# A change to a kernel

A Trainium2 kernel in raw Bass. Each change is traced through the code before it is run; then its result is given, and at the end why.

## The inputs

From the reference program:

~~~python
kernel_name = 'mk_hybrid_d1_jaxref_r8_8fa387'
~~~

The reference program's inputs, by name, type and shape:

~~~text
L0_attn_a_x: float32 [32, 256, 128]
L0_attn_a_Wq: float32 [128, 128]
L0_attn_a_bq: float32 [128]
L0_attn_a_Wk: float32 [128, 128]
L0_attn_a_bk: float32 [128]
L0_attn_a_Wv: float32 [128, 128]
L0_attn_a_bv: float32 [128]
L0_attn_a_Wa: float32 [128, 1]
L0_attn_a_ba: float32 [1]
L0_attn_a_Wb: float32 [128, 1]
L0_attn_a_bb: float32 [1]
L0_attn_a_Wg: float32 [128, 128]
L0_attn_a_bg: float32 [128]
L0_attn_a_Wo: float32 [128, 128]
L0_attn_a_bo: float32 [128]
L0_attn_b_W_in: float32 [128, 772]
L0_attn_b_conv_w: float32 [512, 4]
L0_attn_b_conv_b: float32 [512]
L0_attn_b_dt_bias: float32 [4]
L0_attn_b_A_log: float32 [4]
L0_attn_b_D: float32 [4]
L0_attn_b_norm_w: float32 [256]
L0_attn_b_W_out: float32 [256, 128]
L0_ffn_w_gate: int32 [384, 128]
L0_ffn_w_up: int32 [384, 128]
L0_ffn_w_down: int32 [128, 384]
~~~

## The kernel

This version passes the check below. Parts that the changes do not touch are left out, as marked.

~~~python
import concourse.bass as bass
from concourse import mybir
from contextlib import ExitStack
BATCH, SEQ, DIM = 32, 256, 128
HIDDEN = 384
HEADS, HEAD_DIM, STATE = 4, 64, 128
INNER = HEADS * HEAD_DIM
TAPS = 4
CHUNK = 32
PROJ = 2 * INNER + 2 * STATE + HEADS
P = 128
TILES = BATCH * SEQ // P
GROUP_TILES = 4
GROUP = GROUP_TILES * P
STREAMS = 2
PAIRS = TILES // (GROUP_TILES * STREAMS)
# ... lines 17 to 19 left out
TRI = SEQ + P
# ... lines 21 to 24 left out
LEVELS = (4, 5)
LAG_INV, LAG_END = 2, 3
# ... lines 27 to 33 stand in the diff
TINY = 2.0 ** -12
SPLIT = 1.5 * 2.0 ** 15
FLOOR = -88.0
# ... lines 37 to 39 left out
ACT_TILES = 2
# ... lines 41 to 45 left out
DEQUANT = 1.0 / 127.0
# ... lines 47 to 59 left out
    at, is_from, is_to = c, r < DATA_ROWS, (r >= DATA_ROWS) & (r < 2 * DATA_ROWS)
# ... lines 61 to 76 left out
def build(nc, x_in, Wq, bq, Wk, bk, Wv, bv, Wa, ba, Wb, bb, Wg, bg, Wo, bo,
# ... lines 78 to 83 left out
    with ctx:
        def sb(name, shape, dt=f32):
            return ctx.enter_context(nc.sbuf_tensor(name, shape, dt))
        def sem(name):
            return ctx.enter_context(nc.semaphore(name))
        def upto(n, u):
            return STREAMS * (n - 1) + u + 1
# ... lines 91 to 102 left out
        half_neg = sb("half_neg", [P, STREAMS * GROUP_TILES])
        eps_cols = sb("eps_cols", [P, STREAMS * GROUP_TILES])
# ... lines 105 to 111 left out
        win_sb = sb("win_sb", [P, PROJ])
# ... lines 113 to 118 left out
        dtb_row = sb("dtb_row", [P, HEADS])
        alog_row = sb("alog_row", [P, HEADS])
        aexp_row = sb("aexp_row", [P, HEADS])
# ... lines 122 to 132 left out
        U = range(STREAMS)
        stats = [sb(f"stats{u}", [P, GROUP_TILES, 6]) for u in U]
        mv = [sb(f"mv{u}", [P, GROUP_TILES, 2]) for u in U]
        carrier = [sb(f"carrier{u}", [P, 1]) for u in U]
# ... lines 137 to 143 stand in the diff
        ff = [sb(f"ff{u}", [P, 2 * FF_BLOCKS, GROUP]) for u in U]
        silu_g = [ff[u][:, 0:FF_BLOCKS, :] for u in U]
        xh, xl = ([sb(f"{n}{u}", [P, GROUP], f16) for u in U] for n in ("xh", "xl"))
        hidT = [ff[u][:, FF_BLOCKS:, :] for u in U]
# ... lines 148 to 185 left out
        DT = GROUP_TILES * HEADS
        QCOLS = QUAD * DT
# ... lines 188 to 190 left out
        z_dt, dt_dt = ([sb(f"dt_{n}{k}", [P, QCOLS]) for k in range(2)] for n in ("z", "dt"))
# ... lines 192 to 195 left out
        csum, dstep, coarse0, coarse, fine, Dhi, Dlo, rest = row_tmp
        clamped = rest
        pieces = sb("pieces", [QROWS, PIECES, SEQ], f16)
        pieces_dram = [nc.dram_tensor(f"pieces_dram{k}", [PIECES, QROWS, SEQ], f16).ap() for k in range(2)]
        bank = [[ctx.enter_context(nc.psum_tensor(f"bank{u}_{k}", [P, GROUP], f32)) for k in range(4)]
# ... lines 201 to 203 left out
        conv_bank, mid_bank, step_bank, y_bank = bank[0][0:2], bank[0][2:4], bank[1][0:2], bank[1][2:4]
# ... lines 205 to 208 left out
        consts_set, ff_float, ffT_mm, ffT_done, aexp_done, prep_done = (
            sem("consts_set"), sem("ff_float"), sem("ffT_mm"), sem("ffT_done"), sem("aexp_done"), sem("prep_done"))
        stats_done, mv_done, var_done, rstd_done, shift_done, xn_done, tr_done, xnT_done, x_done = (
# ... lines 212 to 231 left out
        conv_mm, z_mm, xtok_mm, cb_mm, hy_mm, E_mm, dt_mm, conv_init, tap_done, xbc_done, sz_done, xt_done, cb_done = (
# ... lines 233 to 235 left out
        hgam_done, score_done, ydt_done, yT_done, ysq_done, ysum_done, z_done = (
            pace(n) for n in ("hgam_done", "score_done", "ydt_done", "yT_done", "ysq_done", "ysum_done", "z_done"))
        chain_step, diff_step, split_step, e_done, dAT_mm, rows_set, pieces_out = (
            sem(n) for n in ("chain_step", "diff_step", "split_step", "e_done", "dAT_mm", "rows_set", "pieces_out"))
# ... lines 240 to 242 left out
        xh_done, xl_done, gate_mm, up_mm, silu_done, hid_done, hh_done, hl_done, xn_rest = ([sem(f"{n}{u}") for u in U] for n in (
# ... lines 244 to 249 left out
        def cols(k):
            return slice(k * P, (k + 1) * P)
# ... lines 252 to 260 left out
        GROUPS = PAIRS * STREAMS
# ... lines 262 to 265 left out
        def done(n):
            return max(n + 1, 0)
        def past(n):
            return done(n)
# ... lines 270 to 291 left out
        def nth(n):
            return n + 1
# ... lines 294 to 305 left out
        def ssd_ln(h):
            g = h + LN_LEAD
            if LN_LEAD <= g < GROUPS:
                return 2 * GROUPS + g, g % XNT_SETS
            return (2 * GROUPS + g, g - GROUPS) if GROUPS <= g < GROUPS + STREAMS else None
        def ssd_half(h):
# ... lines 312 to 318 stand in the diff
        def quad_cols(g):
# ... lines 320 to 325 stand in the diff
            return ap[:, j * GROUP:(j + 1) * GROUP]
        def tile_at(p, u, t):
            return x_all[:, p % PAIRS * PAIR_COLS + u * GROUP + t * P:p % PAIRS * PAIR_COLS + u * GROUP + (t + 1) * P]
# ... lines 329 to 332 left out
        DT_AT, DA_AT, CSUM_AT, SUM_AT, CHAIN, DIFFS, SPLITS = 15, 16, 17, 19, 19, 6, 6
# ... lines 334 to 465 left out
        def _(pool):
# ... lines 467 to 470 left out
            def ln_rstd_of(n, k):
                u = k % STREAMS
                pool.wait_ge(mv_done, done(n))
                nc.gpsimd.tensor_tensor(var_eps[u][:, :], mv[u][:, :, 1], eps_cols[:, 0:GROUP_TILES], ALU.add).then_inc(var_done, 1)
                pool.wait_ge(var_done, done(n))
                pool.wait_ge(xn_done, done(n - 2))
                nc.gpsimd.tensor_tensor(rstd[u][:, :], var_eps[u][:, :], half_neg[:, 0:GROUP_TILES], ALU.pow).then_inc(rstd_done, 1)
# ... lines 478 to 522 left out
            def ahead(h):
# ... lines 524 to 527 left out
                    pool.wait_ge(second_x_in, 16)
                    pool.wait_ge(third_x_in, 16 * 2)
# ... lines 530 to 563 stand in the diff
                for batch in range(BATCHES):
                    diagonal = cb[g % 2][:, batch * TRI:(batch + 1) * TRI].rearrange("p (s c) -> p s c", c=P)[:, 0:3:2, :]
# ... lines 566 to 568 left out
            def score_of(g, h):
                pool.wait_ge(hgam_done, done(decay_at(g, h, 0)))
                pool.wait_ge(causal_done, done(g))
                pool.wait_ge(hy_mm, past(INNER_BLOCKS * (g - 1) + h // 2))
                nc.gpsimd.tensor_tensor(score[h], cb[g % 2], hgam[h], ALU.mult).then_inc(score_done, 1)
# ... lines 574 to 577 left out
            def diffs(q):
                def turn(n, ins):
                    ins.then_inc(diff_step, 1)
                    if n < DIFFS:
                        pool.wait_ge(diff_step, DIFFS * q + n)
                of_chunk = csum.rearrange("r (c t) -> r c t", t=CHUNK)
                step_of_chunk = dstep.rearrange("r (c t) -> r c t", t=CHUNK)
# ... lines 585 to 592 left out
            def split_sums(q):
                def turn(n, ins):
                    ins.then_inc(split_step, 1)
                    if n < SPLITS:
                        pool.wait_ge(split_step, SPLITS * q + n)
# ... lines 598 to 605 left out
            def space_half(b, e, f, x, turn, d, diff_q, split_q):
# ... lines 607 to 616 left out
                if f is not None:
                    pool.wait_ge(ms_done, done(f))
                    pool.wait_ge(x_done, past(2 * GROUPS + f - 2))
                    nc.gpsimd.tensor_tensor(rms[f % 2], ms[f % 2], half_neg[:, 0:GROUP_TILES], ALU.pow).then_inc(rms_done, 1)
# ... lines 621 to 623 left out
                if diff_q is not None:
                    diffs(diff_q)
                if split_q is not None:
# ... lines 627 to 634 stand in the diff
        @block.scalar
        def _(act):
            def feature_major(k, u, src):
                act.wait_ge(tr_done, upto(k + 1, u))
                nc.scalar.activation(xnT[u][:, :], bank[u][src][:, :], ACT.Copy).then_inc(xnT_done, 1)
            def feature_major_of(n, k, src=end_bank[1]):
                act.wait_ge(tr_done, done(n))
                nc.scalar.activation(xnT[k][:, :], src[:, :], ACT.Copy).then_inc(xnT_done, 1)
            def normalise_of(n, k):
                u = k % STREAMS
                act.wait_ge(shift_done, done(n))
                act.wait_ge(tr_done, done(n - 2))
                for t in range(GROUP_TILES):
                    last = nc.scalar.activation(xn[u][:, cols(t)], x_all[:, n % GROUPS * GROUP + t * P:n % GROUPS * GROUP + (t + 1) * P],
                                                ACT.Identity, scale=rstd[u][:, t:t + 1], bias=shift[u][:, t:t + 1])
                last.then_inc(xn_done, 1)
# ... lines 651 to 692 left out
            def ahead(h):
# ... lines 694 to 702 left out
                if h == GROUPS - SETS:
# ... lines 704 to 719 stand in the diff
                def next_x(u, i):
                    k = (2 * run + 1) * PAIRS + i + 1
                    act.wait_ge(up_mm[u], nth(FF_BLOCKS * (i + 1 + PAIRS * run)))
# ... lines 723 to 725 left out
                def ffn_half(u, i, prev):
                    n = FF_BLOCKS * (i + PAIRS * run)
                    def gate(j):
                        act.wait_ge(gate_mm[u], nth(n + j + 1))
                        act.wait_ge(hid_done[u], nth(n))
                        nc.scalar.activation(silu_g[u][:, j, :], bank[u][(1, 3, 1)[j]][:, :], ACT.Silu,
                                             scale=DEQUANT).then_inc(silu_done[u], 1)
                    def high_hidden(j):
                        act.wait_ge(hid_done[u], nth(n + j + 1))
                        nc.scalar.activation(of_block(hh[u], j), hidT[u][:, j, :], ACT.Copy).then_inc(hh_done[u], 1)
                    gate(0)
                    if prev is not None:
# ... lines 738 to 744 stand in the diff
                    high_x((2 * run + 1) * PAIRS, 0, u)
# ... lines 746 to 752 left out
            def exp_of_quad(q):
                act.wait_ge(chain_step, CHAIN * q + 1)
                nc.scalar.activation(e_dt[:, :], nabs_dt[:, :], ACT.Exp).then_inc(e_done, 1)
            def first_tap(b, r):
                act.wait_ge(conv_mm, done(CONV_BLOCKS * b + r))
                if r < INNER_BLOCKS:
                    act.wait_ge(ydt_done, past(INNER_BLOCKS * (b - 2) + r))
                nc.scalar.activation(xbc[r][b % 2], conv_bank[r % 2][:, :], ACT.Identity,
                                     scale=convw_sb[:, r, TAPS - 1:TAPS],
                                     bias=convb_sb[:, r:r + 1]).then_inc(conv_init, 1)
# ... lines 763 to 783 left out
            def space_half(b, e, f, x, turn, d, exp_q):
# ... lines 785 to 799 left out
                if e is not None:
                    decay_of(e, 0, 0)
# ... lines 802 to 807 stand in the diff
                    decay_of(e, 1, 0)
                if b is not None and e != 0:
                    first_tap(b, 1)
# ... lines 811 to 813 left out
                if x is not None:
                    normalise_of(*x)
                if b is not None:
                    first_tap(b, 2)
# ... lines 818 to 859 stand in the diff
            def stats_at(n, k):
                u = k % STREAMS
                if n >= GROUPS:
                    dve.wait_ge(x_done, done(n - GROUPS))
                for t in range(GROUP_TILES):
                    last = nc.vector.bn_stats(stats[u][:, t, :], x_all[:, n % GROUPS * GROUP + t * P:n % GROUPS * GROUP + (t + 1) * P])
                last.then_inc(stats_done, 1)
                dve.wait_ge(stats_done, done(n))
                nc.vector.memset(carrier[u][:, :], 0.0)
                for t in range(GROUP_TILES):
                    last = nc.vector.bn_aggr(mv[u][:, t, :], stats[u][:, t, :])
                last.then_inc(mv_done, 1)
            def shift_at(n, k):
                u = k % STREAMS
                dve.wait_ge(rstd_done, done(n))
                nc.vector.scalar_tensor_tensor(shift[u][:, :], mv[u][:, :, 0], -1.0, rstd[u][:, :],
                                               ALU.mult, ALU.mult).then_inc(shift_done, 1)
# ... lines 877 to 997 left out
            def ahead(h):
# ... lines 999 to 1006 left out
                if h == GROUPS:
# ... lines 1008 to 1012 left out
                    nc.vector.scalar_tensor_tensor(widest[:, :], wmin[:, :], -1.0, wmax[:, :], ALU.mult, ALU.max).then_inc(widest_step, 1)
                if h == GROUPS + LAG_END - 1:
                    dve.wait_ge(widest_mm, 1)
                    nc.vector.tensor_reduce(widest_all[:, :], inv_bank[0][:, 0:P], AX.X, ALU.max).then_inc(widest_step, 1)
# ... lines 1017 to 1039 stand in the diff
                    nc.vector.tensor_tensor(xl[u][:, :], full[:, :], xh[u][:, :], ALU.subtract).then_inc(xl_done[u], 1)
                def add_residual(u, i):
                    dve.wait_ge(down_mm, upto(i + PAIRS * run + 1, u))
                    nc.vector.scalar_tensor_tensor(x_all[:, group_cols(i, u)], bank[u][3][:, :], DEQUANT,
                                                   x_all[:, group_cols(i, u)], ALU.mult, ALU.add).then_inc(x_done, 1)
                def ffn_half(u, i, prev):
                    n = FF_BLOCKS * (i + PAIRS * run)
                    def hidden(j):
                        dve.wait_ge(silu_done[u], nth(n + j + 1))
                        dve.wait_ge(up_mm[u], nth(n + j + 1))
                        dve.wait_ge(down_mm, max(upto(i + PAIRS * run, u), 0))
                        nc.vector.scalar_tensor_tensor(hidT[u][:, j, :], bank[u][(2, 0, 2)[j]][:, :], DEQUANT,
# ... lines 1052 to 1069 stand in the diff
                for i in range(PAIRS - 1):
                    ffn_half(1, i, i)
# ... lines 1072 to 1075 left out
            def weights_ready():
                dve.wait_ge(later_in, 16 * LATER_DMAS)
# ... lines 1078 to 1091 stand in the diff
                for t in range(GROUP_TILES):
                    xs = x_all[:, e * GROUP + t * P:e * GROUP + (t + 1) * P]
                    last = nc.vector.scalar_tensor_tensor(xs, y_bank[0][:, cols(t)], rms[e % 2][:, t:t + 1], xs,
                                                          ALU.mult, ALU.add)
                last.then_inc(x_done, 1)
            def with_bias(d):
# ... lines 1098 to 1104 stand in the diff
                return at + 1
            def prior(q, at):
                dve.wait_ge(chain_step, CHAIN * q + at)
            def softplus_begin(q):
                z = z_dt[q % 2]
                dve.wait_ge(z_done, done(QUAD * (q + 1) - 1))
                at = chained(q, 0, nc.vector.scalar_tensor_tensor(nabs_dt[:, :], z[:, :], -1.0, z[:, :], ALU.mult, ALU.min))
                chained(q, at, nc.vector.tensor_scalar(relu_dt[:, :], z[:, :], 0.0, None, ALU.max))
            def softplus_middle(q):
# ... lines 1114 to 1119 left out
                at = chained(q, at, nc.vector.tensor_tensor(w_dt[:, :], e_dt[:, :], rec_dt[:, :], ALU.mult))
                prior(q, at)
                at = chained(q, at, nc.vector.tensor_tensor(w2_dt[:, :], w_dt[:, :], w_dt[:, :], ALU.mult))
                prior(q, at)
                at = chained(q, at, nc.vector.tensor_scalar(acc_dt[:, :], w2_dt[:, :], 1.0 / 15, None, ALU.mult))
            def softplus_series(q, first, last):
                at = 7 + first
                for c in SERIES[first:last]:
                    prior(q, at)
                    at = chained(q, at, nc.vector.scalar_tensor_tensor(acc_dt[:, :], acc_dt[:, :], c, w2_dt[:, :],
                                                                       ALU.add, ALU.mult))
            def softplus_end(q):
                at = 13
                prior(q, at)
                at = chained(q, at, nc.vector.scalar_tensor_tensor(acc_dt[:, :], acc_dt[:, :], 1.0, w_dt[:, :], ALU.add, ALU.mult))
                prior(q, at)
                at = chained(q, at, nc.vector.scalar_tensor_tensor(dt_dt[q % 2][:, :], acc_dt[:, :], 2.0, relu_dt[:, :],
# ... lines 1137 to 1139 left out
                at = chained(q, at, nc.vector.tensor_tensor(
# ... lines 1141 to 1144 left out
            def chunk_sums(q):
                dve.wait_ge(dAT_mm, q + 1)
                if q > 0:
                    dve.wait_ge(diff_step, DIFFS * q)
                for c in range(2):
# ... lines 1150 to 1170 stand in the diff
                if q > 0:
                    dve.wait_ge(split_step, SPLITS * q)
                at = CSUM_AT
                at = chained(q, at, nc.vector.tensor_tensor_scan(Dhi, every, coarse, 0.0, ALU.mult, ALU.add))
                at = chained(q, at, nc.vector.tensor_tensor_scan(Dlo, every, fine, 0.0, ALU.mult, ALU.add))
                assert at == SUM_AT
            def split_first():
                def turn(n, ins):
                    ins.then_inc(split_step, 1)
                    if n < SPLITS:
                        dve.wait_ge(split_step, n)
# ... lines 1182 to 1188 left out
            def taps(b, r):
                src_of = conv_bank[r % 2][:, :].rearrange("p (b t) -> p b t", t=SEQ)
                acc_of = xbc[r][b % 2].rearrange("p (b t) -> p b t", t=SEQ)
                for s in range(1, TAPS):
                    if s == 1:
                        dve.wait_ge(conv_init, done(CONV_BLOCKS * b + r))
                    else:
                        dve.wait_ge(tap_done, done(tap_at(b, r, s - 1)))
                    nc.vector.scalar_tensor_tensor(acc_of[:, :, s:SEQ], src_of[:, :, 0:SEQ - s], convw_sb[:, r, TAPS - 1 - s:TAPS - s],
                                                   acc_of[:, :, s:SEQ], ALU.mult, ALU.add).then_inc(tap_done, 1)
            def skip(e, r):
                dve.wait_ge(hy_mm, done(INNER_BLOCKS * e + r))
                dve.wait_ge(out_mm, past(e - 2))
                nc.vector.scalar_tensor_tensor(yT[r][e % 2], xbc[r][e % 2], skip_col[:, r:r + 1], y_bank[r][:, :],
                                               ALU.mult, ALU.add).then_inc(ydt_done, 1)
            def times_dt(b, r):
                dve.wait_ge(xtok_mm, done(token_at(b, r)))
                dve.wait_ge(hy_mm, past(INNER_BLOCKS * (b - 2) + r))
                dve.wait_ge(chain_step, CHAIN * (b // QUAD) + DT_AT)
                by_head = "p (t h c) -> p t h c"
                dt = dt_dt[b // QUAD % 2][:, quad_cols(b)].rearrange("p (t h) -> p t h", h=HEADS)[:, :, 2 * r:2 * r + 2]
                nc.vector.tensor_tensor(
                    xt[b % 2].rearrange(by_head, t=GROUP_TILES, h=HEADS)[:, :, 2 * r:2 * r + 2, :],
# ... lines 1212 to 1226 stand in the diff
                    running_sums(sums_q)
                if b is not None:
                    taps(b, 0)
# ... lines 1230 to 1233 left out
                if f is not None:
                    dve.wait_ge(ms_mm, done(f))
                    dve.wait_ge(rms_done, past(f - 2))
                    nc.vector.tensor_scalar(ms[f % 2], y_bank[1][:, 0:GROUP_TILES], 1.0 / INNER, RMS_EPS,
                                            ALU.mult, ALU.add).then_inc(ms_done, 1)
                if e is not None:
# ... lines 1240 to 1299 stand in the diff
            mm = nc.tensor.matmul
            def transposes(k, u, dst):
                pe.wait_ge(xn_done, upto(k + 1, u))
                for t in range(GROUP_TILES):
                    last = nc.tensor.transpose(bank[u][dst][:, cols(t)], xn[u][:, cols(t)], ident)
                last.then_inc(tr_done, 1)
# ... lines 1306 to 1308 left out
            def transposes_of(n, k, to=end_bank[1]):
                pe.wait_ge(xn_done, done(n))
                for t in range(GROUP_TILES):
                    last = nc.tensor.transpose(to[:, cols(t)], xn[k % 2][:, cols(t)], ident)
                last.then_inc(tr_done, 1)
# ... lines 1314 to 1451 left out
            def ahead(h):
# ... lines 1453 to 1455 left out
                if h == GROUPS + LAG_END - 1:
                    pe.wait_ge(ff_float, 1)
                    pe.wait_ge(g_done, done(GROUPS - 1))
                    for n in range(3):
                        for k in range(FF_BLOCKS):
                            last = nc.tensor.transpose(begin_bank[n][:, cols(k)], ff_raw[:, n, cols(k)], ident)
                        last.then_inc(ffT_mm, 1)
# ... lines 1463 to 1468 stand in the diff
                    it = phase * PAIRS + i
                    n = FF_BLOCKS * (i + PAIRS * run)
# ... lines 1471 to 1475 left out
                    if j == 0:
                        pe.wait_ge(xl_done[u], x_parts(run, i, u))
                        pe.wait_ge(silu_done[u], nth(n))
# ... lines 1479 to 1499 left out
                def ffn_half(u, i, prev):
                    gate_up(u, i, 0)
                    gate_up(u, i, 1)
                    if prev is not None:
# ... lines 1504 to 1516 stand in the diff
                    pe.wait_ge(x_done, upto((2 * run + 1) * PAIRS, u))
                fits = pe.value_load(narrow[0:1, 0:1], min_val=0, max_val=1)
                with pe.If(fits > 0):
                    ffn_of(run, True)
                with pe.Else():
                    ffn_of(run, False)
            pe.wait_ge(narrow_set, 1)
            pe.wait_ge(ffT_done, 6)
# ... lines 1525 to 1539 stand in the diff
                    last = nc.tensor.transpose(mid_bank[1][0:QROWS, cols(c)], dA_dt[:, c * QROWS:(c + 1) * QROWS], ident)
                last.then_inc(dAT_mm, 1)
            def conv(b, r):
                if r < 2:
                    pe.wait_ge(tap_done, past(tap_at(b - 1, r + 2, TAPS - 1)))
                else:
                    pe.wait_ge(tap_done, done(tap_at(b, r - 2, TAPS - 1)))
                mm(conv_bank[r % 2][:, :], win_sb[:, INNER + r * P:INNER + (r + 1) * P], xnT[b % XNT_SETS][:, :],
                   start=True, stop=True).then_inc(conv_mm, 1)
            def gate(g, r):
                mm(mid_bank[r][:, :], win_sb[:, cols(r)], xnT[g % XNT_SETS][:, :], start=True, stop=True).then_inc(z_mm, 1)
            def quad_landed(e):
                landed_rows = 16 * STRIPS * (e // QUAD // 2 + 1)
                pe.wait_ge(to_in[e // QUAD % 2], landed_rows)
                pe.wait_ge(from_in[e // QUAD % 2][e % QUAD], landed_rows)
            def log_decay(e, h, batch):
                j, side = e % QUAD, e // QUAD % 2
                to = step_bank[batch]
                at = batch * HEADS + h
                pe.wait_ge(hgam_done, past(decay_at(e, h, batch) - BATCHES))
                mm(to[:, 0:TRI], from_slab[side][j][:, at * P:(at + 1) * P], to_rows[side][:, at * TRI:(at + 1) * TRI],
                   start=True, stop=True).then_inc(E_mm, 1)
# ... lines 1562 to 1583 left out
            def space_half(b, e, f, x, turn, d, rows_q):
# ... lines 1585 to 1610 left out
                if d is not None:
                    if e is not None:
                        pe.wait_ge(xt_done, done(token_at(e, 1)))
                    of_token(d)
                if rows_q is not None:
                    pe.wait_ge(xt_done, done(token_at(e, 1)))
# ... lines 1617 to 1628 stand in the diff
                    elif d is not None:
                        pe.wait_ge(z_done, done(d))
                    products(e, 1)
                    if turn is not None:
# ... lines 1633 to 1638 stand in the diff
                    pe.wait_ge(ysum_done, done(f))
                    pe.wait_ge(ydt_done, done(INNER_BLOCKS * f + 1))
                    for t in range(GROUP_TILES):
                        last = mm(y_bank[1][:, t:t + 1], ysq[0][f % 2][:, cols(t)], ones_col[:, :], start=True, stop=True)
                    last.then_inc(ms_mm, 1)
                if b is not None:
                    if e is not None:
                        pe.wait_ge(cb_done, done(turned_pair(e, 1)))
                    else:
                        pe.wait_ge(z_done, done(d))
# ... lines 1649 to 1658 left out
                if f is not None:
                    pe.wait_ge(yT_done, done(INNER_BLOCKS * f + 1))
                    for t in range(GROUP_TILES):
                        for r in range(INNER_BLOCKS):
                            last = mm(y_bank[0][:, cols(t)], yT[r][f % 2][:, cols(t)], wout_sb[:, r, :],
                                      start=(r == 0), stop=(r == INNER_BLOCKS - 1))
                    last.then_inc(out_mm, 1)
# ... lines 1666 to 1697 stand in the diff
            for h in range(1, SSD_HALVES):
                space_half(*ssd_half(h), quad_at(h, 2))
            ffn(1)
# ... lines 1701 to 1722 left out
~~~

## The check

Each version is built for the chip and then run in the instruction-level simulator with its race detector on. The run must end, and the outputs must be finite and agree with the reference within bounds. A version can fail by a data race, a semaphore race, a deadlock, NaN or inf, wrong values, a read of memory that it has not written, or a refusal by the build. The simulator fills memory that was never written with NaN and refuses most reads of bytes that still belong to an earlier tile. The race detector takes semaphore waits and drains, with what follows from them, as order. Queue order serves between TensorE's matmuls and transposes, except in the row-tile case below; on another engine it does not order a compute instruction's write after an earlier compute instruction's read, whatever the distance. It also counts as data races, when nothing orders them, two engines on one PSUM bank and 32-partition quadrant, reads included; two matmuls from different row tiles of one tiling mode into one bank and quadrant; and two Pool instructions in which different Q7 cores both read or both write the same 16 partitions, the cores being counted from each operand's start partition. A wait on an engine's compute instruction covers its earlier compute instructions. Most reads of SBUF or PSUM bytes last written under another tensor's name are refused, padding included.

## Change 1, to the kernel above

~~~diff
--- before.py
+++ after.py
@@ -27,7 +27,8 @@
 KAB = P + 2
 XNT_SETS = 8
 QUAD = 4
-LN_LEAD, DT_LEAD = 8, 7
+LN_LEAD, DT_LEAD = 7, 6
+PAIRS_AHEAD = 3
 PIECES = 3
 STRIPS = 2
 DATA_ROWS = QUAD * STRIPS * PIECES
@@ -137,7 +138,8 @@
         var_eps = [sb(f"var_eps{u}", [P, GROUP_TILES]) for u in U]
         rstd = [sb(f"rstd{u}", [P, GROUP_TILES]) for u in U]
         shift = [sb(f"shift{u}", [P, GROUP_TILES]) for u in U]
-        pair_mv, pair_var = sb("pair_mv", [P, STREAMS * GROUP_TILES, 2]), sb("pair_var", [P, STREAMS * GROUP_TILES])
+        pair_var = sb("pair_var", [P, STREAMS * GROUP_TILES])
+        pair_mv = [sb(f"pair_mv{k}", [P, STREAMS * GROUP_TILES, 2]) for k in range(2)]
         pair_rstd, pair_shift = ([sb(f"{n}{k}", [P, STREAMS * GROUP_TILES]) for k in range(2)] for n in ("pair_rstd", "pair_shift"))
         xn = [sb(f"xn{u}", [P, GROUP]) for u in U]
         xnT = [sb(f"xnT{k}", [P, GROUP]) for k in range(XNT_SETS)]
@@ -312,7 +314,8 @@
             return ssd_group(h), ssd_group(h - 1), ssd_group(h - 2), ssd_ln(h), ssd_ln(h - 1), \
                 ssd_group(h + DT_LEAD) if h <= GROUPS - DT_LEAD else None
         SSD_HALVES = GROUPS + 2
-        dt_psum = slice(TRI, TRI + DT)
+        def dt_psum(d):
+            return slice(TRI + d % QUAD * DT, TRI + (d % QUAD + 1) * DT)
         def quad_at(h, stage):
             q, left = divmod(h - stage + QUAD, QUAD)
             return q if left == 0 and 1 <= q < GROUPS // QUAD else None
@@ -320,6 +323,10 @@
             return slice(g % QUAD * DT, (g % QUAD + 1) * DT)
         def x_parts(run, i, u):
             return nth(run * PAIRS + i + 1)
+        def last_pair(run):
+            return PAIRS + (run == 0)
+        def pairs_before(run):
+            return (PAIRS + PAIRS_AHEAD) * run
         def pair_n(run, p):
             return STREAMS * ((2 * run + 1) * PAIRS + p)
         def of_block(ap, j):
@@ -530,34 +537,34 @@
                 if h == LAG_END + SETS:
                     pool.wait_ge(rest_x_in, 16 * (PAIRS - 4))
             in_order(attention_half, ahead)
+            def pair_ln(run, p):
+                n = pair_n(run, p)
+                pool.wait_ge(mv_done, done(n + 1))
+                nc.gpsimd.tensor_tensor(pair_var[:, :], pair_mv[p % 2][:, :, 1], eps_cols[:, :], ALU.add).then_inc(var_done, STREAMS)
+                pool.wait_ge(var_done, done(n + 1))
+                pool.wait_ge(xn_done, done(n - 3))
+                nc.gpsimd.tensor_tensor(pair_rstd[p % 2][:, :], pair_var[:, :], half_neg[:, :], ALU.pow).then_inc(rstd_done, STREAMS)
+            def normalise_rest(run, p, u):
+                n = pair_n(run, p)
+                pool.wait_ge(shift_done, done(n + 1))
+                pool.wait_ge(tr_done, done(n + u - 2))
+                for t in range(ACT_TILES, GROUP_TILES):
+                    at = u * GROUP_TILES + t
+                    last = nc.gpsimd.tensor_scalar(xn[u][:, cols(t)], tile_at(p, u, t), pair_rstd[p % 2][:, at:at + 1],
+                                                   pair_shift[p % 2][:, at:at + 1], ALU.mult, ALU.add)
+                last.then_inc(xn_rest[u], 1)
             def ffn(run):
-                def pair_ln(p):
-                    n = pair_n(run, p)
-                    pool.wait_ge(mv_done, done(n + 1))
-                    nc.gpsimd.tensor_tensor(pair_var[:, :], pair_mv[:, :, 1], eps_cols[:, :], ALU.add).then_inc(var_done, STREAMS)
-                    pool.wait_ge(var_done, done(n + 1))
-                    pool.wait_ge(xn_done, done(n - 3))
-                    nc.gpsimd.tensor_tensor(pair_rstd[p % 2][:, :], pair_var[:, :], half_neg[:, :], ALU.pow).then_inc(rstd_done, STREAMS)
-                def normalise_rest(p, u):
-                    n = pair_n(run, p)
-                    pool.wait_ge(shift_done, done(n + 1))
-                    pool.wait_ge(tr_done, done(n + u - 2))
-                    for t in range(ACT_TILES, GROUP_TILES):
-                        at = u * GROUP_TILES + t
-                        last = nc.gpsimd.tensor_scalar(xn[u][:, cols(t)], tile_at(p, u, t), pair_rstd[p % 2][:, at:at + 1],
-                                                       pair_shift[p % 2][:, at:at + 1], ALU.mult, ALU.add)
-                    last.then_inc(xn_rest[u], 1)
                 def low_hidden(i, u, j):
                     pool.wait_ge(hh_done[u], nth(SPLIT_BLOCKS * (i + PAIRS * run) + j + 1))
                     nc.gpsimd.tensor_tensor(of_block(hl[u], j), hidT[u][:, j, :], of_block(hh[u], j), ALU.subtract).then_inc(hl_done[u], 1)
-                pair_ln(1)
+                pair_ln(run, 1)
                 for i in range(PAIRS):
                     for u in U:
-                        normalise_rest(i + 1, u)
+                        normalise_rest(run, i + 1, u)
                         for j in range(SPLIT_BLOCKS):
                             low_hidden(i, u, j)
-                    if i + 2 <= PAIRS:
-                        pair_ln(i + 2)
+                    if i + 2 <= last_pair(run):
+                        pair_ln(run, i + 2)
             ffn(0)
             def causal_products(g):
                 pool.wait_ge(cb_done, done(turned_pair(g, 0)))
@@ -627,8 +634,12 @@
                     split_sums(split_q)
                 if e is not None:
                     gated_y(e, 0)
-            for g in range(2, LN_LEAD + 1):
-                ln_rstd_of(2 * GROUPS + g, g)
+            for p in range(1, 1 + PAIRS_AHEAD):
+                for u in U:
+                    normalise_rest(0, PAIRS + p, u)
+                if p < PAIRS_AHEAD:
+                    pair_ln(0, PAIRS + p + 1)
+            diffs(0)
             for h in range(1, SSD_HALVES):
                 space_half(*ssd_half(h), quad_at(h, 2), quad_at(h, 3))
             ffn(1)
@@ -704,16 +715,16 @@
                     act.wait_ge(later_in, 16 * LATER_DMAS)
                     nc.scalar.activation(ff_raw[:, :, :], ff_int[:, :, :], ACT.Copy).then_inc(ff_float, 1)
             in_order(attention_half, ahead)
+            def normalise_some(run, p, u):
+                n = pair_n(run, p)
+                act.wait_ge(shift_done, done(n + 1))
+                act.wait_ge(tr_done, done(n + u - 2))
+                for t in range(ACT_TILES):
+                    at = u * GROUP_TILES + t
+                    last = nc.scalar.activation(xn[u][:, cols(t)], tile_at(p, u, t), ACT.Identity,
+                                                scale=pair_rstd[p % 2][:, at:at + 1], bias=pair_shift[p % 2][:, at:at + 1])
+                last.then_inc(xn_done, 1)
             def ffn(run):
-                def normalise(p, u):
-                    n = pair_n(run, p)
-                    act.wait_ge(shift_done, done(n + 1))
-                    act.wait_ge(tr_done, done(n + u - 2))
-                    for t in range(ACT_TILES):
-                        at = u * GROUP_TILES + t
-                        last = nc.scalar.activation(xn[u][:, cols(t)], tile_at(p, u, t), ACT.Identity,
-                                                    scale=pair_rstd[p % 2][:, at:at + 1], bias=pair_shift[p % 2][:, at:at + 1])
-                    last.then_inc(xn_done, 1)
                 def high_x(k, i, u):
                     act.wait_ge(xnT_done, upto(k + 1, u))
                     nc.scalar.activation(xh[u][:, :], xnT[u][:, :], ACT.Copy).then_inc(xh_done[u], 1)
@@ -738,7 +749,7 @@
                         next_x(1 - u, prev)
                     gate(1)
                     high_hidden(0)
-                    normalise(i + 1, u)
+                    normalise_some(run, i + 1, u)
                     high_hidden(1)
                     gate(2)
                 for u in U:
@@ -802,6 +813,8 @@
                     decay_of(e, 1, 1)
                 if b is not None and e != 0:
                     first_tap(b, 0)
+                if exp_q is not None:
+                    exp_of_quad(exp_q)
                 if e is not None:
                     products_out(e, 1)
                     products_out(e, 0)
@@ -818,42 +831,35 @@
                 if e is not None:
                     decay_of(e, 3, 1)
                     decay_of(e, 3, 0)
-                if exp_q is not None:
-                    exp_of_quad(exp_q)
                 if b is not None:
                     silu_z(b, 1)
                     first_tap(b, 3)
                     silu_x(b, 1)
                     silu_z(b, 0)
-            def normalise_ahead(g):
-                normalise_of(2 * GROUPS + g, g)
+            def normalise_ahead(p):
+                for u in U:
+                    normalise_some(0, PAIRS + p, u)
             def feature_major_ahead(g):
-                feature_major_of(2 * GROUPS + g, g, mid_bank[0])
-            normalise_ahead(2)
-            normalise_ahead(3)
-            first_tap(0, 0)
+                feature_major_of(2 * GROUPS + g, g, (mid_bank, step_bank)[g % 2][0])
+            nc.scalar.activation(aexp_row[:, :], alog_row[:, :], ACT.Exp).then_inc(aexp_done, 1)
+            normalise_ahead(1)
             feature_major_ahead(2)
             feature_major_ahead(3)
-            normalise_ahead(4)
+            first_tap(0, 0)
+            normalise_ahead(2)
+            exp_of_quad(0)
+            feature_major_ahead(4)
+            feature_major_ahead(5)
             first_tap(0, 1)
-            nc.scalar.activation(aexp_row[:, :], alog_row[:, :], ACT.Exp).then_inc(aexp_done, 1)
-            feature_major_ahead(4)
-            exp_of_quad(0)
-            normalise_ahead(5)
-            feature_major_ahead(5)
+            normalise_ahead(3)
+            feature_major_ahead(6)
             first_tap(0, 2)
-            normalise_ahead(6)
-            feature_major_ahead(6)
-            normalise_ahead(7)
-            feature_major_ahead(7)
             first_tap(0, 3)
-            normalise_ahead(8)
-            exp_of_quad(1)
             silu_z(0, 1)
             silu_x(0, 1)
             silu_z(0, 0)
             for h in range(1, SSD_HALVES):
-                space_half(*ssd_half(h), quad_at(h, 0))
+                space_half(*ssd_half(h), quad_at(h, 1))
             ffn(1)
         @block.vector
         def _(dve):
@@ -1017,23 +1023,23 @@
                     dve.wait_ge(widest_step, 4)
                     nc.vector.tensor_scalar(narrow[:, :], widest_all[:, :], NARROW, None, ALU.is_le).then_inc(narrow_set, 1)
             in_order(attention_half, ahead)
+            def pair_stats(run, p, u):
+                n = pair_n(run, p) + u
+                dve.wait_ge(x_done, done(n - GROUPS))
+                for t in range(GROUP_TILES):
+                    last = nc.vector.bn_stats(stats[u][:, t, :], tile_at(p, u, t))
+                last.then_inc(stats_done, 1)
+                dve.wait_ge(stats_done, done(n))
+                nc.vector.memset(carrier[u][:, :], 0.0)
+                for t in range(GROUP_TILES):
+                    last = nc.vector.bn_aggr(pair_mv[p % 2][:, u * GROUP_TILES + t, :], stats[u][:, t, :])
+                last.then_inc(mv_done, 1)
+            def pair_shifts(run, p):
+                dve.wait_ge(rstd_done, done(pair_n(run, p) + 1))
+                nc.vector.scalar_tensor_tensor(pair_shift[p % 2][:, :], pair_mv[p % 2][:, :, 0], -1.0, pair_rstd[p % 2][:, :],
+                                               ALU.mult, ALU.mult).then_inc(shift_done, STREAMS)
             def ffn(run, meanwhile, at_end):
                 phase = 2 * run + 1
-                def pair_stats(p, u):
-                    n = pair_n(run, p) + u
-                    dve.wait_ge(x_done, done(n - GROUPS))
-                    for t in range(GROUP_TILES):
-                        last = nc.vector.bn_stats(stats[u][:, t, :], tile_at(p, u, t))
-                    last.then_inc(stats_done, 1)
-                    dve.wait_ge(stats_done, done(n))
-                    nc.vector.memset(carrier[u][:, :], 0.0)
-                    for t in range(GROUP_TILES):
-                        last = nc.vector.bn_aggr(pair_mv[:, u * GROUP_TILES + t, :], stats[u][:, t, :])
-                    last.then_inc(mv_done, 1)
-                def pair_shifts(p):
-                    dve.wait_ge(rstd_done, done(pair_n(run, p) + 1))
-                    nc.vector.scalar_tensor_tensor(pair_shift[p % 2][:, :], pair_mv[:, :, 0], -1.0, pair_rstd[p % 2][:, :],
-                                                   ALU.mult, ALU.mult).then_inc(shift_done, STREAMS)
                 def low_x(i, u):
                     dve.wait_ge(xh_done[u], x_parts(run, i, u))
                     full = xnT[u] if i == 0 else bank[u][0]
@@ -1052,18 +1058,18 @@
                                                        silu_g[u][:, j, :], ALU.mult, ALU.mult).then_inc(hid_done[u], 1)
                     hidden(0)
                     if u == 0:
-                        pair_shifts(i + 1)
+                        pair_shifts(run, i + 1)
                         low_x(i, 1)
                     elif i + 1 < PAIRS:
                         low_x(i + 1, 0)
                     hidden(1)
-                    if i + 2 <= PAIRS:
-                        pair_stats(i + 2, u)
+                    if i + 2 <= last_pair(run):
+                        pair_stats(run, i + 2, u)
                     if prev is not None:
                         add_residual(1 - u, prev)
                     hidden(2)
                 for u in U:
-                    pair_stats(1, u)
+                    pair_stats(run, 1, u)
                 low_x(0, 0)
                 meanwhile()
                 ffn_half(0, 0, None)
@@ -1078,14 +1084,15 @@
                 for k in range(INNER_BLOCKS):
                     nc.vector.tensor_scalar(wout_sb[:, k, :], wout_raw[:, k, :], normw_col[:, k:k + 1], None,
                                             ALU.mult).then_inc(prep_done, 1)
-            def stats_ahead(g):
-                stats_at(2 * GROUPS + g, g)
-            def shift_ahead(g):
-                shift_at(2 * GROUPS + g, g)
-            def first_stats():
-                stats_ahead(2)
-                stats_ahead(3)
-            ffn(0, weights_ready, first_stats)
+            def stats_ahead(p, u):
+                pair_stats(0, PAIRS + p, u)
+            def shifts_ahead(p):
+                pair_shifts(0, PAIRS + p)
+            def next_statistics():
+                stats_ahead(2, 0)
+                shifts_ahead(1)
+                stats_ahead(2, 1)
+            ffn(0, weights_ready, next_statistics)
             def add_residual(e):
                 dve.wait_ge(out_mm, done(e))
                 dve.wait_ge(rms_done, done(e))
@@ -1098,7 +1105,7 @@
                 dve.wait_ge(dt_mm, done(d))
                 nc.vector.tensor_tensor(
                     z_dt[d // QUAD % 2][:, quad_cols(d)].rearrange("p (t h) -> p t h", h=HEADS),
-                    mid_bank[1][:, dt_psum].rearrange("p (t h) -> p t h", h=HEADS),
+                    mid_bank[1][:, dt_psum(d)].rearrange("p (t h) -> p t h", h=HEADS),
                     dtb_row[:, :].unsqueeze(1).broadcast_to([P, GROUP_TILES, HEADS]), ALU.add).then_inc(z_done, 1)
             def chained(q, at, ins):
                 ins.then_inc(chain_step, 1)
@@ -1150,21 +1157,6 @@
                     last = nc.vector.tensor_tensor_scan(csum[:, cols(c)], keep[0:QROWS, :], mid_bank[1][0:QROWS, cols(c)], 0.0,
                                                         ALU.mult, ALU.add)
                 last.then_inc(chain_step, 1)
-            def diffs_first():
-                def turn(n, ins):
-                    ins.then_inc(diff_step, 1)
-                    if n < DIFFS:
-                        dve.wait_ge(diff_step, n)
-                of_chunk = csum.rearrange("r (c t) -> r c t", t=CHUNK)
-                step_of_chunk = dstep.rearrange("r (c t) -> r c t", t=CHUNK)
-                prior(0, CSUM_AT)
-                turn(1, nc.vector.tensor_tensor(step_of_chunk[:, :, 1:CHUNK], of_chunk[:, :, 1:CHUNK],
-                                                of_chunk[:, :, 0:CHUNK - 1], ALU.subtract))
-                turn(2, nc.vector.tensor_copy(step_of_chunk[:, :, 0:1], of_chunk[:, :, 0:1]))
-                turn(3, nc.vector.tensor_scalar(coarse0, dstep, FLOOR, SPLIT, ALU.max, ALU.add))
-                turn(4, nc.vector.tensor_scalar(coarse, coarse0, SPLIT, None, ALU.subtract))
-                turn(5, nc.vector.tensor_scalar(clamped, dstep, FLOOR, None, ALU.max))
-                turn(6, nc.vector.tensor_tensor(fine, clamped, coarse, ALU.subtract))
             def running_sums(q):
                 every = ones_col[0:QROWS, :].broadcast_to([QROWS, SEQ])
                 dve.wait_ge(diff_step, DIFFS * (q + 1))
@@ -1212,15 +1204,13 @@
                     mid_bank[r][:, :].rearrange(by_head, t=GROUP_TILES, h=2),
                     dt.unsqueeze(3).broadcast_to([P, GROUP_TILES, 2, HEAD_DIM]), ALU.mult).then_inc(xt_done, 1)
             def space_half(b, e, f, x, turn, d, quads):
-                begin_q, series_q, chunk_q, sums_q = quads
+                begin_q, chunk_q, sums_q = quads
                 if x is not None:
                     stats_at(*x)
                 if d is not None:
                     with_bias(d)
                 if begin_q is not None:
                     softplus_begin(begin_q)
-                if series_q is not None:
-                    softplus_series(series_q, 0, 3)
                 if chunk_q is not None:
                     chunk_sums(chunk_q)
                 if sums_q is not None:
@@ -1240,60 +1230,49 @@
                     times_dt(e, 0)
                 if b is not None:
                     taps(b, 2)
+                if begin_q is not None:
+                    softplus_middle(begin_q)
+                    softplus_series(begin_q, 0, 3)
                 if f is not None:
                     add_residual(f)
                 if b is not None:
                     taps(b, 3)
                 if begin_q is not None:
-                    softplus_middle(begin_q)
-                if series_q is not None:
-                    softplus_series(series_q, 3, 6)
-                    softplus_end(series_q)
+                    softplus_series(begin_q, 3, 6)
+                    softplus_end(begin_q)
                 if e is not None:
                     skip(e, 0)
                     skip(e, 1)
                 if b is not None:
                     times_dt(b, 1)
             with_bias(0)
-            shift_ahead(2)
-            shift_ahead(3)
-            stats_ahead(4)
             with_bias(1)
-            taps(0, 0)
-            stats_ahead(5)
+            stats_ahead(3, 0)
+            shifts_ahead(2)
+            stats_ahead(3, 1)
             with_bias(2)
-            shift_ahead(4)
             with_bias(3)
             softplus_begin(0)
-            shift_ahead(5)
-            taps(0, 1)
-            softplus_middle(0)
-            softplus_series(0, 0, 6)
             dve.wait_ge(aexp_done, 1)
             nc.vector.tensor_scalar(aneg_row[:, :], aexp_row[:, :], -1.0, None, ALU.mult).then_inc(prep_done, 1)
             dve.wait_ge(prep_done, INNER_BLOCKS + 1)
+            softplus_middle(0)
+            softplus_series(0, 0, 6)
             softplus_end(0)
-            stats_ahead(6)
+            shifts_ahead(3)
             chunk_sums(0)
-            diffs_first()
+            taps(0, 0)
+            with_bias(4)
+            with_bias(5)
+            taps(0, 1)
             running_sums(0)
             split_first()
-            shift_ahead(6)
-            stats_ahead(7)
             taps(0, 2)
-            shift_ahead(7)
-            stats_ahead(8)
-            with_bias(4)
-            with_bias(5)
-            shift_ahead(8)
+            with_bias(6)
             taps(0, 3)
-            with_bias(6)
-            with_bias(7)
-            softplus_begin(1)
             times_dt(0, 1)
-            softplus_middle(1)
             for h in range(1, SSD_HALVES):
-                space_half(*ssd_half(h), [quad_at(h, stage) for stage in range(QUAD)])
+                space_half(*ssd_half(h), [quad_at(h, stage) for stage in range(1, QUAD)])
             ffn(1, lambda: None, lambda: None)
         @block.tensor
         def _(pe):
@@ -1463,6 +1442,16 @@
                     pe.wait_ge(widest_step, 3)
                     nc.tensor.transpose(inv_bank[0][:, 0:P], widest[:, 0:1].broadcast_to([P, P]), ident).then_inc(widest_mm, 1)
             in_order(attention_half, ahead)
+            def of_token(d):
+                pe.wait_ge(xnT_done, done(2 * GROUPS + d))
+                pe.wait_ge(z_done, past(d - QUAD))
+                if d == 0:
+                    pe.wait_ge(x_done, upto(2 * PAIRS, 0))
+                for t in range(GROUP_TILES):
+                    at = dt_psum(d).start + t * HEADS
+                    last = mm(mid_bank[1][:, at:at + HEADS], xnT[d % XNT_SETS][:, cols(t)], win_sb[:, PROJ - HEADS:PROJ],
+                              start=True, stop=True)
+                last.then_inc(dt_mm, 1)
             def ffn_of(run, exact16):
                 phase = 2 * run + 1
                 def gate_up(u, i, j):
@@ -1504,13 +1493,15 @@
                         down(1 - u, prev)
                     gate_up(u, i, 2)
                     pe.wait_ge(hid_done[u], nth(FF_BLOCKS * (i + PAIRS * run) + 2))
-                    pe.wait_ge(xn_rest[u], nth(i + PAIRS * run + 1))
+                    pe.wait_ge(xn_rest[u], nth(i + pairs_before(run) + 1))
                     transposes(phase * PAIRS + i + 1, u, 0)
                 ffn_half(0, 0, None)
                 with pe.Fori(0, PAIRS - 1) as i:
                     ffn_half(1, i, i)
                     ffn_half(0, i + 1, i)
                 ffn_half(1, PAIRS - 1, PAIRS - 1)
+                if run == 0:
+                    of_token(0)
                 down(1, PAIRS - 1)
             def ffn(run):
                 for u in U:
@@ -1525,15 +1516,6 @@
             pe.wait_ge(consts_set, 3)
             pe.wait_ge(later_in, 16 * LATER_DMAS)
             ffn(0)
-            pe.wait_ge(x_done, upto(2 * PAIRS, 0))
-            def of_token(d):
-                pe.wait_ge(xnT_done, done(2 * GROUPS + d))
-                pe.wait_ge(z_done, past(d - 1))
-                for t in range(GROUP_TILES):
-                    at = TRI + t * HEADS
-                    last = mm(mid_bank[1][:, at:at + HEADS], xnT[d % XNT_SETS][:, cols(t)], win_sb[:, PROJ - HEADS:PROJ],
-                              start=True, stop=True)
-                last.then_inc(dt_mm, 1)
             def steps_to_rows(q):
                 pe.wait_ge(chain_step, CHAIN * q + DA_AT)
                 for c in range(2):
@@ -1617,12 +1599,9 @@
                     if d is not None:
                         pe.wait_ge(z_done, done(d))
                     steps_to_rows(rows_q)
-                if e == 0:
-                    quad_landed(e)
-                    log_decay(e, 0, 1)
-                    log_decay(e, 0, 0)
-                if e is not None:
-                    log_decay(e, 1, 1)
+                if e is not None:
+                    if e > 0:
+                        log_decay(e, 1, 1)
                     pe.wait_ge(xt_done, done(token_at(e, 1)))
                     if rows_q is not None:
                         pe.wait_ge(chain_step, CHAIN * rows_q + CSUM_AT)
@@ -1633,6 +1612,11 @@
                         pe.wait_ge(xnT_done, done(turn[0]))
                     pe.wait_ge(sz_done, done(turned_pair(e, 0)))
                     products(e, 0)
+                    if e == 0:
+                        quad_landed(e)
+                        log_decay(e, 0, 1)
+                        log_decay(e, 0, 0)
+                        log_decay(e, 1, 1)
                     log_decay(e, 1, 0)
                     log_decay(e, 2, 1)
                 if f is not None:
@@ -1666,32 +1650,30 @@
                 if b is not None:
                     conv(b, 3)
             def turn_ahead(g):
-                if g > 2:
-                    pe.wait_ge(xnT_done, done(2 * GROUPS + g - 1))
-                transposes_of(2 * GROUPS + g, g, mid_bank[0])
-            of_token(0)
+                pe.wait_ge(xn_rest[g % STREAMS], nth(PAIRS + g // STREAMS))
+                if g >= 2 * STREAMS:
+                    pe.wait_ge(xnT_done, done(2 * GROUPS + g - STREAMS))
+                transposes_of(2 * GROUPS + g, g, (mid_bank, step_bank)[g % 2][0])
             of_token(1)
-            conv(0, 0)
             turn_ahead(2)
             turn_ahead(3)
             of_token(2)
             of_token(3)
-            conv(0, 1)
+            conv(0, 0)
             turn_ahead(4)
             turn_ahead(5)
-            pe.wait_ge(z_done, done(QUAD - 1))
-            steps_to_rows(0)
-            conv(0, 2)
-            turn_ahead(6)
-            pe.wait_ge(chain_step, CSUM_AT)
+            conv(0, 1)
             of_token(4)
             of_token(5)
+            steps_to_rows(0)
+            turn_ahead(6)
+            conv(0, 2)
+            of_token(6)
             conv(0, 3)
-            turn_ahead(7)
-            of_token(6)
-            of_token(7)
+            pe.wait_ge(chain_step, CSUM_AT)
             pe.wait_ge(z_done, done(DT_LEAD))
             gate(0, 1)
+            pe.wait_ge(xn_rest[1], nth(PAIRS + PAIRS_AHEAD))
             pe.wait_ge(xnT_done, done(2 * GROUPS + LN_LEAD - 1))
             pe.wait_ge(x_done, upto(2 * PAIRS, 1))
             pe.wait_ge(prep_done, INNER_BLOCKS + 1)
~~~

### Trace

1. Hunks in order.
 - Constants: LN_LEAD 8→7, DT_LEAD 7→6, new PAIRS_AHEAD=3.
 - `pair_mv` becomes two buffers; `pair_var` stays single.
 - `dt_psum(d)`: columns 384+16·(d%4) of `mid_bank[1]`, four slots instead of one.
 - New `last_pair` and `pairs_before`.
 - Pool: `pair_ln` and `normalise_rest` are hoisted; pairs 9 to 11 replace `ln_rstd_of`; `diffs(0)` moves to Pool.
 - Act: `normalise_some` is hoisted; `exp_of_quad` moves; the ahead schedule is rewritten, with turns read from `mid_bank[0]` and `step_bank[0]`.
 - DVE: `pair_stats` and `pair_shifts` are hoisted; `next_statistics` is new; `diffs_first` is removed; softplus for a quad runs in one half; the prologue is reordered.
 - PE: `of_token` is hoisted, its wait goes from `past(d - 1)` to `past(d - QUAD)`, and `of_token(0)` enters `ffn_of`. The `xn_rest` count, `log_decay` for e=0, `turn_ahead` and the prologue order all change.

2. Counts. TILES = 64, PAIRS = 8, GROUPS = 16. `pair_n(0, 8+p)` = 32+2p, so pairs 9, 10 and 11 are groups 34 to 39, or g = 2 to 7. `ssd_ln(1)` gives g = 8, and `ssd_ln(0)` gives g = 7 as the turn of half 1. `turn_ahead` covers 2 to 6. No group is skipped or repeated.

3. `xn_rest` values. `nth(n)` returns n+1, and `act.wait_ge(hid_done[u], nth(n))` with n=0 precedes the first `hidden(0)`, so these counters evidently start at 1 (the setting line is left out). Pool adds 8 in ffn(0) and 3 ahead. `turn_ahead(2)` asks nth(9), which is nine increments: eight plus pair 9. The wait before the loop asks nth(11), which is 8+3. Run 1 starts from `pairs_before(1)` = 11. The numbers agree.

4. Do `pair_mv` and `stats` get overwritten under a reader? Pair 10 writes `pair_mv[0]`, last read by `pair_shifts` of pair 8 on DVE and `pair_ln` of pair 8 on Pool. The DVE shift waited for `rstd_done`, which follows Pool's read. DVE's own read is covered by `dve.wait_ge(stats_done, done(n))`, a wait on a later DVE instruction, before `bn_aggr`. `stats[0]` of pair 10 is written after pair 9, u=1 waited `stats_done` 36, which covers `bn_aggr` of (9,0). Ordered.

5. Pair 9 reuses `pair_rstd[1]` and `pair_shift[1]`. `pair_ln(0, 9)` waits `xn_done` 32, so Act has finished pair 7, and its own `var_done` wait covers Pool's reads. `pair_shifts` then waits `rstd_done`. `xn[u]` is rewritten after `tr_done` done(n+u-2), for instance 33 for group 34. These hold.

6. Can the new prologue deadlock? PE: token 1, turns 2 and 3, tokens 2 and 3, conv 0, turns 4 and 5, conv 1, tokens 4 and 5, `steps_to_rows(0)`, turn 6, conv 2, token 6, conv 3. Act's `exp_of_quad(0)` needs `softplus_begin(0)`, hence z 0 to 3, all from tokens ahead of anything it blocks. Turn 4 needs `shifts_ahead(2)`, which DVE issues after `with_bias(1)`. Conv 2 needs `taps(0, 0)`, which follows `chunk_sums(0)`, fed by `steps_to_rows(0)` earlier on PE. Turn 6 needs `normalise_ahead(3)`, after `first_tap(0, 1)`, after conv 1. No cycle appears in the printed lines.

7. `of_token(0)` inside `ffn_of` writes bank[0][3], which is `mid_bank[1]`. It waits `x_done` upto(16,0) = 31, the residual of group 30, the last reader of that bank in stream 0. DVE's `add_residual(0, 7)` needs only `down(0, 7)`, issued earlier on PE. `xnT_done` 33 comes from Act's `next_x(0, 7)`, whose printed wait is on `up_mm[0]`. No hang, and no old reader remains.

8. Does `of_token(1)` now meet `with_bias(0)`? Token 0 fills columns 384 to 399 and increments `dt_mm` to 1. DVE then runs `with_bias(0)`, which reads `mid_bank[1][:, dt_psum(d)]` on all 128 partitions. Token 1 fills columns 400 to 415 of the same bank on all 128 partitions. Its waits are `xnT_done` done(33) = 34 and `z_done` past(1-4) = done(-3) = 0. The bytes are disjoint. The Trainium skill's PSUM page says a collision goes by bank and 32-partition quadrant, not by address, so a TensorE write and a VectorE read of different columns in one bank still collide. The question is whether another wait orders them.

9. Candidate orders. `xnT_done` 34 is Act's transposed copy of group 33, produced by Act at the end of ffn(0); its sources are PE's transposes of pair 8 and the normalisation before them, all older than `with_bias(0)`. `down(1, 7)` sits between the two tokens on PE and feeds on hidden data DVE made before `with_bias(0)`. In the DVE program `with_bias(0)` comes after the whole of `ffn(0, ...)`, and its only signal is `z_done`. The removed line `pe.wait_ge(z_done, past(d - 1))` asked for 1 here; the new one asks for 0. In the other direction, `with_bias(0)` waits only for `dt_mm` ≥ 1, so it does not wait for token 1. Neither access precedes the other.

10. Is that pair isolated? `of_token(2)` waits `z_done` 0 and `xnT_done` 35. That chain leads through turn 2, `xn_done` and `xn_rest`, then `shift_done` from `shifts_ahead(1)`, which sits in `next_statistics`, before `with_bias(0)`. So token 2 is unordered with `with_bias(0)` and `with_bias(1)` as well. Token 3 needs only group 35, from that same shift, and is in the same state.

11. `of_token(6)` follows `steps_to_rows(0)`, and the wait `pe.wait_ge(chain_step, CSUM_AT)` that stood before token 4 now stands after conv(0, 3). `chunk_sums(0)` on DVE scans `mid_bank[1][0:QROWS, cols(c)]`. Token 6 asks `z_done` past(2) = 3 and `xnT_done` 39; the latter depends on `shifts_ahead(3)`, which DVE issues before `chunk_sums(0)`. This is another unordered write and read in the bank, in the quadrants of QROWS.

12. Other places, briefly. `steps_to_rows(0)` loses its explicit `z_done` wait, but chain step 16 comes from DVE after `with_bias(3)`, which covers those reads. Odd turns write bank[1][0], whose last reader is Act's copy of group 33; token 1's `xnT_done` wait covers it. `diffs(0)` has its later lines left out. Dropping series_q from the quads list matches the stages 1 to 3 now passed.

13. Ranking. No hang or bad count was found, and values would probably come out right if timing happened to separate the accesses. The first fault met is at the end of ffn(0): PE's `of_token(1)` against DVE's `with_bias(0)` in bank[0][3], with nothing ordering them; tokens 2, 3 and 6 repeat it. A detector that counts two engines on one bank and quadrant as a race should report it, so the forecast is a data race.

Verdict before the run: it fails with a data race (chance of passing: 6 in 100).

### Result

The version failed with a data race.

~~~text
PsumBankConflict: PSUM bank conflict (core 0): DVE READ(bank0_3) and the earlier PE WRITE(bank0_3) both use PSUM bank 3, partitions 0-31, and nothing orders them: the earlier instruction is PE instruction #1722 and engine DVE is only synchronized with PE instructions through #1718.
Prior Instruction I-10234 :  PE Matmult out=[dt.float32@bank0_3_set+412:[[512, 128], [1, 4]]] in=[dt.float32@win_sb_set+768:[[772, 128], [1, 4]], dt.float32@xnT1_set+384:[[512, 128], [1, 128]]] start_tensor_calc=True stop_tensor_calc=True tile_size=(128, 128) tile_position=(0, 0)  update:S[dt_mm]++1
Current Instruction I-6573 : DVE TensorTensor wait:S[dt_mm]>=1 out=[dt.float32@dt_z0_set:[[64, 128], [1, 16]]] in=[dt.float32@bank0_3_set+384:[[512, 128], [1, 16]], dt.float32@dtb_row_set:[[4, 128], [0, 4], [1, 4]]] op=AluOpType.add  update:S[z_done]++1
~~~

## Trying a fix

Steps 8 to 11 found it: PE #1722, `of_token(1)`'s last matmul at bank0_3+412, against DVE `with_bias(0)` at +384; DVE is ordered only through #1718. Every token needs its predecessor's `z_done`; token 5 must then follow `steps_to_rows(0)`, since `with_bias(4)` waits behind `chunk_sums(0)`.

~~~diff
--- before.py
+++ after.py
@@ -1445,5 +1445,5 @@
             def of_token(d):
                 pe.wait_ge(xnT_done, done(2 * GROUPS + d))
-                pe.wait_ge(z_done, past(d - QUAD))
+                pe.wait_ge(z_done, past(d - 1))
                 if d == 0:
                     pe.wait_ge(x_done, upto(2 * PAIRS, 0))
@@ -1665,8 +1665,8 @@
             conv(0, 1)
             of_token(4)
-            of_token(5)
             steps_to_rows(0)
             turn_ahead(6)
             conv(0, 2)
+            of_token(5)
             of_token(6)
             conv(0, 3)
~~~

Each token now writes `mid_bank[1]` only after the previous `with_bias`. Token 5 waits for `z_done` 5, later on DVE than `chunk_sums(0)`, so tokens 5 and 6 clear that read too. The new risk is a deadlock, but `conv(0, 2)` needs only `taps(0, 0)`, and `with_bias(5)` precedes `taps(0, 1)`, which `conv(0, 3)` awaits. A second fault may hide in half 1, where `log_decay` for group 0 now follows the turn's wait and Act's order is partly left out. Chance of passing: 77 in 100.

The patched version passed the check.

The pass confirms the cause and that the new order does not deadlock; the patched version was not run on a chip. The patch cures the fault, but gives up tokens running ahead: with `past(d - 1)` the four slots of `dt_psum` bring no freedom. "Every token needs its predecessor's `z_done`" is false for tokens 4 and 5 ahead of `steps_to_rows(0)`. Their `xnT_done` waits already put them after `with_bias(3)`: Act makes those copies after `exp_of_quad(0)`, which waits for a chain step that DVE issues after `with_bias(3)`. `with_bias(4)` follows both tokens through `dAT_mm`, so moving token 5 and making it wait for 5 orders more than the fault asks. The `log_decay` risk, partly about left-out lines, did not appear.

## Why change 1 failed

The deciding rule is the check's, and the Trainium skill's PSUM page gives it too: two engines collide by bank and 32-partition quadrant, so disjoint columns do not help. Before the change, `past(d - 1)` asked for `z_done` 1 at token 1, and so held its write behind the read of token 0.

A chip is exposed too: the skill page says the hardware does not arbitrate, raises `PSUM_COLLISION`, and colliding reads mostly return wrong data when the accesses overlap. Whether they would overlap in this kernel is not run.

The trace in hindsight. The forecast was right. Steps 8 and 9 decided it, with the exact pair and the right values, 1 against 0.

Step 11 is false in "another unordered write and read": `conv(0, 2)` stands before token 6 on PE and waits for `taps(0, 0)`, which DVE issues after `chunk_sums(0)`, as step 6 itself noted. Token 6 does lack an order, but against `with_bias(4)` and `with_bias(5)`, since it asks `z_done` 3 only. So step 13's list holds for token 6 by another pair; the patched version removes it by asking for 6. Tokens 2 and 3 in step 10 are sound and also removed there. The list rightly leaves out tokens 4 and 5: they ask only `z_done` 1 and 2, but the chain through `exp_of_quad(0)` and `xnT_done` orders them after `with_bias(3)`.

Step 3 assumed a starting count of 1, and step 12's last reader rests partly on left-out lines. The message names only the first pair.

To carry over. When a PSUM region is split into slots so that a TensorE wait can be loosened, check whether the slots share a bank and quadrant with a slot that another engine may still read or write. Disjoint columns do not order them, so the wait must stay unless another chain of waits gives the order.
